# A change to a kernel

A Trainium2 kernel in raw Bass. Each change is traced through the code before it is run; then its result is given, and at the end why.

## The inputs

From the reference program:

~~~python
kernel_name = 'mk_seq_postln_d1_jaxref_r4_cb6094'
_drawn_inputs = setup_inputs
def setup_inputs(seed: int=0):
    np.random.seed(seed)
    _w = jnp.asarray
    def _L0_attn_setup():
        import jax, jax.numpy as jnp
        import numpy as np
        B, T, D = (4, 1024, 256)
        def _rmsnorm(y, w):
            return y * jax.lax.rsqrt(jnp.mean(y * y, axis=-1, keepdims=True) + 1e-06) * w
        key = jax.random.key(seed)
        ks = jax.random.split(key, 6)
        std = np.sqrt(2.0 / D).astype(np.float32)
        return {'x': jax.random.normal(ks[0], (B, T, D), dtype=jnp.float32), 'Wr': jax.random.normal(ks[1], (D, D), dtype=jnp.float32) * std, 'Wk': jax.random.normal(ks[2], (D, D), dtype=jnp.float32) * std, 'Wv': jax.random.normal(ks[3], (D, D), dtype=jnp.float32) * std, 'Wo': jax.random.normal(ks[4], (D, D), dtype=jnp.float32) * std, 'decay': jnp.ones((D,), dtype=jnp.float32) * 0.99, 'ln_w': jnp.ones((D,), dtype=jnp.float32)}
    _L0_attn_in = _L0_attn_setup()
    def _L0_ffn_setup():
        import jax, jax.numpy as jnp
        import numpy as np
        def _binarize(w):
            alpha = jax.lax.stop_gradient(jnp.mean(jnp.abs(w), axis=1, keepdims=True))
            bw = alpha * jnp.sign(w)
            return w + jax.lax.stop_gradient(bw - w)
        key = jax.random.key(seed)
        k1, k2, k3, k4, k5 = jax.random.split(key, 5)
        D, H = (256, 1024)
        x = jax.random.normal(k1, (64, 196, D), dtype=jnp.float32)
        w1 = jax.random.normal(k2, (H, D), dtype=jnp.float32) * 0.02
        b1 = jax.random.normal(k3, (H,), dtype=jnp.float32) * 0.02
        w2 = jax.random.normal(k4, (D, H), dtype=jnp.float32) * 0.02
        b2 = jax.random.normal(k5, (D,), dtype=jnp.float32) * 0.02
        return {'x': x, 'w1': w1, 'b1': b1, 'w2': w2, 'b2': b2}
    _L0_ffn_in = _L0_ffn_setup()
    _d = {'L0_attn_x': _L0_attn_in['x'], 'L0_attn_Wr': _L0_attn_in['Wr'], 'L0_attn_Wk': _L0_attn_in['Wk'], 'L0_attn_Wv': _L0_attn_in['Wv'], 'L0_attn_Wo': _L0_attn_in['Wo'], 'L0_attn_decay': _L0_attn_in['decay'], 'L0_attn_ln_w': _L0_attn_in['ln_w'], 'L0_ffn_w1': _L0_ffn_in['w1'], 'L0_ffn_b1': _L0_ffn_in['b1'], 'L0_ffn_w2': _L0_ffn_in['w2'], 'L0_ffn_b2': _L0_ffn_in['b2']}
    _x0 = _d['L0_attn_x']
    _d['L0_attn_x'] = jax.random.normal(jax.random.fold_in(jax.random.key(seed), 1), (8, 2048, 256), dtype=_x0.dtype)
    del _x0
    return _d
def setup_inputs(seed=0):
    import zlib
    import numpy as np
    out = dict(_drawn_inputs(seed))
    spreads = {'L0_attn_decay': (0.9900000095367432, 0.2), 'L0_attn_ln_w': (1.0, 0.2)}
    factors = {'L0_ffn_b1': 8.0, 'L0_ffn_b2': 2.923}
    for name, (base, spread) in spreads.items():
        noise = np.random.default_rng([zlib.crc32(name.encode()), seed]).standard_normal(out[name].shape)
        drawn = base * np.exp(spread * noise) if base else spread * noise
        out[name] = jnp.asarray(drawn.astype(out[name].dtype))
    for name, factor in factors.items():
        out[name] = (out[name] * factor).astype(out[name].dtype)
    return out
~~~

## The kernel

This version passes the check below. Parts that the changes do not touch are left out, as marked.

~~~python
import concourse.bass as bass
from concourse import mybir
from contextlib import ExitStack
P = 128
def postln_layer_kernel(nc, x, Wr, Wk, Wv, Wo, decay, ln_w, w1, b1, w2, b2, out):
    fp32, fp16, bf16 = mybir.dt.float32, mybir.dt.float16, mybir.dt.bfloat16
    ALU, ACT, AX = mybir.AluOpType, mybir.ActivationFunctionType, mybir.AxisListType
    B, T, D = x.shape
    H = w1.shape[0]
    CH = 512
    CPB = T // CH
    NCH = B * CPB
    TT = CH // P
    DC = D // P
    HC = H // P
# ... lines 16 to 27 left out
    with ctx:
# ... lines 29 to 48 left out
        decay_f = sb("decay_f", [P, DC, CH])
        clip_g = sb("clip_g", [P, DC, T])
# ... lines 51 to 53 left out
        w1_in = sb("w1_in", [P, HC, D])
        w2_in = sb("w2_in", [P, DC, H])
        w1_sgn = sb("w1_sgn", [P, HC, D], fp16)
        w2_sgn = sb("w2_sgn", [P, DC, H], fp16)
# ... lines 58 to 72 left out
        r_tanh = sb("r_tanh", [P, DC, CH])
        k_sb = sb("k_sb", [P, DC, CH])
        kvg = sb("kvg", [P, DC, CH])
        state = [sb(f"state{n}", [P, DC, CH]) for n in range(2)]
        y = sb("y", [P, DC, CH])
        y_hi = sb("y_hi", [P, DC, CH], fp16)
        y_lo = sb("y_lo", [P, DC, CH], fp16)
# ... lines 80 to 83 left out
        y_sq = sb("y_sq", [P, DC, CH])
        y_sqs = sb("y_sqs", [P, CH])
        ms = sb("ms", [P, TT])
# ... lines 87 to 97 left out
        hid = sb("hid", [P, HC, CH])
        hid_hi = sb("hid_hi", [P, HC, CH], fp16)
        hid_lo = sb("hid_lo", [P, HC, CH], fp16)
        z_t = sb("z_t", [P, DC, CH])
# ... lines 102 to 113 left out
        ps_o = ctx.enter_context(nc.psum_tensor("ps_o", [P, 2, CH], fp32))
        ps_f = ctx.enter_context(nc.psum_tensor("ps_f", [P, 2, CH], fp32))
        ps_r = ctx.enter_context(nc.psum_tensor("ps_r", [P, 3, CH], fp32))
        ps_s = ctx.enter_context(nc.psum_tensor("ps_s", [P, CH], fp32))
        f1_bank = [ps_f[:, 0, :], ps_f[:, 1, :], ps_r[:, 2, :]]
        NF = len(f1_bank)
# ... lines 120 to 129 left out
        s_wo_in, s_w1_in, s_w2_in = (sem(n) for n in ("wo_in_s", "w1_in_s", "w2_in_s"))
# ... lines 131 to 133 left out
        s_setup_pe, s_setup_ev, s_setup_v, s_setup_a = (sem(n) for n in ("setup_pe", "setup_ev", "setup_v", "setup_a"))
        s_sgn, s_sgn2, s_wcopy, s_ready = sem("sgn_s"), sem("sgn2_s"), sem("wcopy_s"), sem("weights_ready_s")
        s_winv, s_wscl, s_proj_hi, s_alpha = sem("winv_s"), sem("wscl_s"), sem("proj_hi_s"), sem("alpha_s")
        s_clip = sem("clip_s")
# ... lines 138 to 141 left out
        s_xtmp = sem("xtmp_s")
        s_tx, s_xh, s_xl, s_xt = sem("tx_s"), sem("xh_s"), sem("xl_s"), sem("xt_s")
        s_proj, s_r, s_kg, s_kvg = sem("proj_s"), sem("r_s"), sem("kg_s"), sem("kvg_s")
        s_scan, s_y, s_ysq, s_ysqs = sem("scan_s"), sem("y_s"), sem("ysq_s"), sem("ysqs_s")
# ... lines 146 to 149 left out
        s_o, s_ms, s_rms, s_u = sem("o_s"), sem("ms_s"), sem("rms_s"), sem("u_s")
# ... lines 151 to 154 left out
        s_f1, s_gelu, s_hh, s_hl = sem("f1_s"), sem("gelu_s"), sem("hh_s"), sem("hl_s")
# ... lines 156 to 172 left out
        def tile_groups(left):
            n = HC // 2 if left > 2 else 1
            return [slice(h, h + n) for h in range(0, HC, n)]
        POOL_TILES = [1, 3]
        ACT_TILES = [h for h in range(HC) if h not in POOL_TILES]
        quarter = [slice(0, HC // 4), slice(HC // 4, HC // 2)]
        block = ctx.enter_context(nc.Block())
        @block.sync
        def _(sp):
# ... lines 182 to 193 left out
            sp.dma_start(w1_in[:, :, :], w1.rearrange("(c p) d -> p c d", p=P)).then_inc(s_w1_in, 16)
            sp.dma_start(w2_in[:, :, :], w2.rearrange("(c p) h -> p c h", p=P)).then_inc(s_w2_in, 16)
            load(2, 0, 2)
            load(3, 0, 3)
            def transpose(dst, src):
                return sp.dma_start(dst[:, :, :, :, :].rearrange("p s tt dc t -> p (s tt dc) t"),
                                    src[:, :, :, :].rearrange("p s tt d -> p (s tt d)"), transpose=True)
# ... lines 201 to 220 left out
        def _(pe):
            def transposes(dst, src, c):
                for tt in range(TT):
                    for dc in range(DC):
                        last = nc.tensor.transpose(banks(dst)[:, tt, dc * P:(dc + 1) * P],
                                                   src[:, tt, dc * P:(dc + 1) * P], ident[:, :])
                return last
            def TX(c, b, j, first=False, slot=0):
# ... lines 229 to 232 left out
                transposes(x_bank[slot][:, 0:DC, :], x_in[j], c).then_inc(s_tx, 1)
            def R(c, first, looped=True, ecs=range(DC), slot=0, ms=range(3)):
                if looped:
                    pe.wait_ge(s_xt, 16 * c - 16)
                pe.wait_ge(s_xh, c + 1)
                pe.wait_ge(s_xl, c + 1)
                for ec in ecs:
                    for m in ms:
                        if m == 0 and (ec or slot):
                            pe.wait_ge(s_kg, DC * c + ec)
                        if m == 1 and (ec or slot):
                            pe.wait_ge(s_kvg, DC * c + ec)
                        if m == 2 and (ec or not first):
                            pe.wait_ge(s_r, DC * c + ec)
                        if m == 2 and not ec and looped:
                            pe.wait_ge(s_gelu, HC * c - 2 * HC + 6)
                        if first and not ec:
                            pe.wait_ge(s_setup_ev, m + 1)
                        n = 0
                        for w, xx in ((proj_hi, x_split[slot][0]), (proj_hi, x_split[slot][1]),
                                      (proj_lo, x_split[slot][0])):
                            for dc in range(DC):
                                last = nc.tensor.matmul(ps_r[:, m, :], w[:, m, dc, ec * P:(ec + 1) * P],
                                                        xx[:, :, dc, :], start=(n == 0), stop=(n == 3 * DC - 1))
                                n += 1
                        last.then_inc(s_proj, 1)
            def O(c, k, last_chunk=False):
                dst = o_last if last_chunk else o_tok
                pe.wait_ge(s_ysqs, c + 1)
                for tt in range(TT):
                    last = nc.tensor.matmul(ps_s[:, tt:tt + 1], y_sqs[:, tt * P:(tt + 1) * P], ones_col[:, :],
                                            start=True, stop=True)
                last.then_inc(s_sums, 1)
                pe.wait_ge(s_yh, c + 1)
                pe.wait_ge(s_yl, c + 1)
                if k >= 2 and not last_chunk:
                    pe.wait_ge(s_zadd, c - 1)
                elif k == 1:
                    pe.wait_ge(s_wcopy, 4)
                for tt in range(TT):
                    n = 0
                    for dc in range(DC):
                        for yy, w in ((y_hi, wo_hi), (y_hi, wo_lo), (y_lo, wo_hi)):
                            last = nc.tensor.matmul(dst[:, tt, :], yy[:, dc, tt * P:(tt + 1) * P], w[:, dc, :],
                                                    start=(n == 0), stop=(n == 3 * DC - 1))
                            n += 1
                last.then_inc(s_o, 1)
            def T1(c, j, first):
                pe.wait_ge(s_x1, TT * c + TT)
                if not first:
                    pe.wait_ge(s_gelu, HC * c)
                transposes(ps_f[:, :, :], res[j], c).then_inc(s_t1, 1)
            def F1(c, left, tiles=range(HC), moved=False):
                if moved:
                    pe.wait_ge(s_x1t, 16 * c + 16)
                pe.wait_ge(s_x1h, c + 1)
                pe.wait_ge(s_x1l, c + 1)
                for hc in tiles:
                    if hc == 0 and moved:
                        pe.wait_ge(s_gelu, HC * c)
                    if hc == NF - 1:
                        pe.wait_ge(s_r, DC * c + DC * min(left, 2))
                    if hc >= NF:
                        pe.wait_ge(s_gelu, HC * c + hc - NF + 1)
                    for dc in range(DC):
                        for n, xx in enumerate((x1_hi, x1_lo)):
                            last = nc.tensor.matmul(f1_bank[hc % NF], w1T[:, dc, hc * P:(hc + 1) * P],
                                                    xx[:, :, dc, :], start=(dc == 0 and n == 0),
                                                    stop=(dc == DC - 1 and n == 1))
                    last.then_inc(s_f1, 1)
            def sum_xbound(c):
                pe.wait_ge(s_xmax, c + 1)
                nc.tensor.matmul(ps_bounds[:, DC:DC + 1], ones_16[:, :], bounds_16[:, DC:DC + 1], start=True,
                                 stop=True).then_inc(s_xbounds, 1)
            def sum_bounds(c, left):
                pe.wait_ge(s_ysq, 2 * c + 2)
                if left > 3:
                    pe.wait_ge(s_xtmp, c + 2)
                nc.tensor.matmul(ps_bounds[:, 0:DC], ones_16[:, :], bounds_16[:, 0:DC], start=True,
                                 stop=True).then_inc(s_bounds, 1)
            def sum_wmax(dst, m, n, maxima):
                pe.wait_ge(s_wmax, maxima)
                nc.tensor.matmul(dst, ones_16[:, :], w_max_16[:, m:m + n], start=True,
                                 stop=True).then_inc(s_wsum, 1)
            def F2(c, left, groups):
# ... lines 318 to 322 left out
                for tiles in groups:
                    for dc in range(DC):
                        for hc in tiles:
# ... lines 326 to 354 left out
            def w1_transposes():
                pe.wait_ge(s_sgn, 1)
                pe.wait_ge(s_setup_v, 2)
                for dc in range(DC):
                    bank = ps_f[:, dc, :].bitcast(fp16)
                    for hc in range(HC):
                        last = nc.tensor.transpose(bank[:, hc * P:(hc + 1) * P],
                                                   w1_sgn[:, hc, dc * P:(dc + 1) * P], ident16[:, :])
                last.then_inc(s_setup_pe, 1)
            def w2_transposes():
                pe.wait_ge(s_sgn2, 1)
                pe.wait_ge(s_u, TT)
                for half in range(2):
                    bank = ps_o[:, half, :].bitcast(fp16)
                    for h4 in range(HC // 2):
                        for dc in range(DC):
                            hc = half * (HC // 2) + h4
                            last = nc.tensor.transpose(bank[:, h4 * D + dc * P:h4 * D + (dc + 1) * P],
                                                       w2_sgn[:, dc, hc * P:(hc + 1) * P], ident16[:, :])
                last.then_inc(s_setup_pe, 1)
            def prologue():
                pe.wait_ge(s_ident, 2)
                TX(0, 0, 0, True)
                sum_xbound(0)
                for n in range(3):
# ... lines 380 to 382 left out
                    else:
                        pe.wait_ge(s_xtmp, 1)
                    sum_wmax(ps_wmax[:, n:n + 1], n, 1, n + 1)
                for n in range(3 * TT):
                    nc.tensor.transpose(ps_f[:, 1, 0:P], ident[:, :], ident[:, :])
                R(0, True, looped=False, ecs=(0,), ms=range(2))
                pe.wait_ge(s_wscl, 3)
                sum_xbound(1)
                R(0, True, looped=False, ecs=(0,), ms=(2,))
                pe.wait_ge(s_setup_ev, 3)
                wo_transposes()
                sum_wmax(ps_womax, 3, 2, 5)
                TX(1, 0, 1, True, slot=1)
                R(0, True, looped=False, ecs=(1,))
# ... lines 397 to 408 stand in the diff
                pe.wait_ge(s_xtmp, 3)
                sum_wmax(ps_wmax[:, 5:6], 5, 1, 6)
                F1(0, NCH, range(NF))
                pe.wait_ge(s_ready, 2)
                sum_bounds(1, 0)
                F1(0, NCH, range(NF, HC))
                w2_transposes()
                O(1, 1)
                pe.wait_ge(s_ms, 2)
                sum_xbound(3)
            def step(i, b, j, left):
                if left > 2:
                    R(i + 2, False)
                if left > 2:
                    F2(i, left, (range(0, HC // 2), range(HC // 2, HC)))
                else:
                    F2(i, left, (range(0, 1), range(1, 2)))
                if left == 2:
                    T1(i + 1, (j + 1) % CPB, False)
                if left < 3:
                    F2(i, left, [range(h, h + 2) for h in range(2, HC, 2)])
                if left > 1:
                    F1(i + 1, left - 1, range(0, 2), left > 2)
                T2(i)
                if left > 2:
                    pe.wait_ge(s_ms, i + 2)
                    sum_bounds(i + 2, left)
                    F1(i + 1, left - 1, range(2, 3), True)
                    mid = HC - 2 if left > 3 else HC // 2 + 1
                    F1(i + 1, left - 1, range(3, mid), True)
                    O(i + 2, 2, last_chunk=left == 3)
                    F1(i + 1, left - 1, range(mid, HC - 1), True)
                    if left > 4:
                        pe.wait_ge(s_ms, i + 3)
                        sum_xbound(i + 4)
                    F1(i + 1, left - 1, range(HC - 1, HC), True)
                elif left > 1:
                    F1(i + 1, left - 1, range(2, HC))
            steps_of(pe, prologue, step)
        @block.scalar
        def _(act):
            def xh(c, j, slot=0):
                act.wait_ge(s_tx, c + 1)
                act.wait_ge(s_xscl, c + 1)
                nc.scalar.activation(flat(x_split[slot][0]), banks(x_bank[slot][:, 0:DC, :]), ACT.Copy,
                                     scale=x_scl[:, j, 0:1]).then_inc(s_xh, 1)
            def r_gates(c, j, ecs=range(DC)):
                act.wait_ge(s_xun, c + 1)
                for ec in ecs:
                    act.wait_ge(s_proj, 6 * c + 3 * ec + 3)
                    nc.scalar.activation(r_tanh[:, ec, :], ps_r[:, 2, :], ACT.Tanh,
                                         scale=x_scl[:, j, 4:5]).then_inc(s_r, 1)
            def ysq(c, ecs=range(DC)):
                for ec in ecs:
                    act.wait_ge(s_y, 2 * c + ec + 1)
                    nc.scalar.activation(y_sq[:, ec, :], y[:, ec, :], ACT.Square,
                                         accum_out=bounds[:, ec:ec + 1]).then_inc(s_ysq, 1)
            def yh(c):
                act.wait_ge(s_yscl, c + 1)
                nc.scalar.activation(y_hi[:, :, :], y[:, :, :], ACT.Copy, scale=y_scl[:, :]).then_inc(s_yh, 1)
# ... lines 469 to 480 left out
            def gelu(c, tiles=range(HC)):
                for hc in tiles:
                    act.wait_ge(s_f1, HC * c + hc + 1)
                    nc.scalar.activation(hid[:, hc, :], f1_bank[hc % NF], ACT.Gelu,
                                         bias=b1c[:, hc:hc + 1],
                                         scale=f1_scale[:, hc:hc + 1]).then_inc(s_gelu, 1)
# ... lines 487 to 496 left out
            def hh(c, part):
                act.wait_ge(s_gelu, HC * c + part.stop)
# ... lines 499 to 509 left out
            nc.scalar.activation(dec_c[:, 1, :], dec_c[:, 0, :], ACT.Sigmoid).then_inc(s_setup_a, 1)
            act.wait_ge(s_setup_v, 1)
            nc.scalar.activation(dec_c[:, 2, :], dec_c[:, 1, :], ACT.Ln).then_inc(s_setup_a, 1)
            xh(0, 0)
            for n in range(3):
                act.wait_ge(s_setup_pe, n + 1)
                act.wait_ge(s_wscl, n + 1)
                nc.scalar.activation(proj_hi[:, n].rearrange("p c e -> p (c e)"), proj_bank[n], ACT.Copy,
                                     scale=w_scl[:, n:n + 1]).then_inc(s_proj_hi, 1)
            def clip_table(n):
                cols = slice(n * CH, (n + 1) * CH)
                for dc in range(DC):
                    nc.scalar.activation(clip_g[:, dc, cols], steps[:, cols], ACT.Exp, bias=log_clip[:, :],
                                         scale=dec_c[:, 2, dc:dc + 1]).then_inc(s_setup_a, 1)
            def wo_split_hi():
                act.wait_ge(s_setup_pe, 4)
                act.wait_ge(s_lnw, 1)
# ... lines 527 to 532 stand in the diff
                    nc.scalar.activation(abs_w1[:, hc, :], w1_in[:, hc, :], ACT.Abs,
                                         accum_out=alpha1[:, hc:hc + 1]).then_inc(s_alpha, 1)
            def alphas2():
                act.wait_ge(s_w2_in, 16)
                for dc in range(DC):
                    nc.scalar.activation(abs_w2[:, dc, :], w2_in[:, dc, :], ACT.Abs,
                                         accum_out=alpha2[:, dc:dc + 1]).then_inc(s_alpha, 1)
            def w1_copies():
                act.wait_ge(s_setup_pe, 5)
                for dc in range(DC):
                    nc.scalar.activation(w1T[:, dc, :], ps_f[:, dc, :].bitcast(fp16), ACT.Copy).then_inc(s_wcopy, 1)
            def w2_copies():
                act.wait_ge(s_setup_pe, 6)
                for half in range(2):
                    dst = w2T[:, half * 4:half * 4 + 4, :].rearrange("p a d -> p (a d)")
                    nc.scalar.activation(dst, ps_o[:, half, :].bitcast(fp16), ACT.Copy).then_inc(s_wcopy, 1)
            def prologue():
                act.wait_ge(s_setup_a, 2)
                act.wait_ge(s_const, 1)
                clip_table(0)
                r_gates(0, 0, (0,))
                wo_split_hi()
# ... lines 555 to 572 stand in the diff
                yh(1)
                gelu(0, range(NF, HC))
                w2_copies()
                act.wait_ge(s_ready, 2)
                hh(0, tile_groups(NCH)[0])
                act.wait_ge(s_alpha, HC + DC + 1)
            def step(i, b, j, left):
                if left > 2:
                    r_gates(i + 2, (j + 2) % CPB, (0,))
                    x1h_rows(i + 1, (j + 1) % CPB)
                    hh(i, tile_groups(left)[1])
                    r_gates(i + 2, (j + 2) % CPB, (1,))
                elif left > 1:
                    x1h(i + 1, 2)
                if left > 3:
                    xh_rows(i + 3, (j + 3) % CPB)
                if left > 2:
                    ysq(i + 2, (0,))
                zt(i)
                if left > 2:
                    ysq(i + 2, (1,))
                if left > 3:
                    gelu(i + 1, range(0, 3))
                    yh(i + 2)
                    gelu(i + 1, range(3, HC - 2))
                    hh(i + 1, tile_groups(left - 1)[0])
                    gelu(i + 1, range(HC - 2, HC))
                    norm2(i, j)
                elif left > 1:
                    if left > 2:
                        gelu(i + 1, range(0, 3))
                        yh(i + 2)
                        gelu(i + 1, range(3, 4))
                    for part in tile_groups(left - 1):
                        if part.start > 3 or left == 2:
                            gelu(i + 1, range(part.start, part.stop))
# ... lines 609 to 614 left out
        def _(dve):
            def xmax(c, b, j):
                dve.wait_ge(s_x_in[j], 16 * b + 16)
                nc.vector.tensor_reduce(bounds[:, DC:DC + 1], x_in[j][:, :, :], AX.XY, ALU.max,
                                        apply_absolute_value=True).then_inc(s_xmax, 1)
            def xl(c, j, slot=0):
                dve.wait_ge(s_xh, c + 1)
                nc.vector.scalar_tensor_tensor(out=flat(x_split[slot][1]), in0=banks(x_bank[slot][:, 0:DC, :]),
                                               scalar=x_scl[:, j, 0:1], in1=flat(x_split[slot][0]), op0=ALU.mult,
                                               op1=ALU.subtract).then_inc(s_xl, 1)
            def take_xbound(c, j):
                dve.wait_ge(s_xbounds, c + 1)
                nc.vector.tensor_scalar(x_scl[:, j, 1:2], ps_bounds[:, DC:DC + 1], TINY, 1.0 / TOP, ALU.max,
                                        ALU.mult).then_inc(s_xtmp, 1)
            def take_bounds(c):
                dve.wait_ge(s_bounds, c + 1)
                nc.vector.tensor_reduce(y_q[:, 0:1], ps_bounds[:, 0:DC], AX.X, ALU.add).then_inc(s_yq, 1)
                dve.wait_ge(s_yq, c + 1)
                nc.vector.tensor_scalar(y_q[:, 1:2], y_q[:, 0:1], 1.0 / YTOP ** 2, TINY, ALU.mult,
                                        ALU.max).then_inc(s_yq2, 1)
            def kvs(c, j, ec):
                dve.wait_ge(s_xun, c + 1)
                dve.wait_ge(s_proj, 6 * c + 3 * ec + 1)
                nc.vector.scalar_tensor_tensor(out=k_sb[:, ec, :], in0=ps_r[:, 0, :], scalar=x_scl[:, j, 2:3],
                                               in1=clip_g[:, ec, j * CH:(j + 1) * CH], op0=ALU.mult,
                                               op1=ALU.mult).then_inc(s_kg, 1)
                dve.wait_ge(s_proj, 6 * c + 3 * ec + 2)
                dve.wait_ge(s_kg, DC * c + ec + 1)
                nc.vector.scalar_tensor_tensor(out=kvg[:, ec, :], in0=ps_r[:, 1, :], scalar=x_scl[:, j, 3:4],
                                               in1=k_sb[:, ec, :], op0=ALU.mult,
                                               op1=ALU.mult).then_inc(s_kvg, 1)
            def scans(c, j, ec):
                dve.wait_ge(s_kvg, DC * c + ec + 1)
                dve.wait_ge(s_r, DC * c + ec + 1)
                first = state[(j + 1) % 2][:, ec, CH - 1:CH] if j % CPB else 0.0
                nc.vector.tensor_tensor_scan(state[j % 2][:, ec, :], decay_f[:, ec, :], kvg[:, ec, :], first,
                                             ALU.mult, ALU.add).then_inc(s_scan, 1)
                dve.wait_ge(s_scan, 2 * c + ec + 1)
                nc.vector.scalar_tensor_tensor(out=y[:, ec, :], in0=r_tanh[:, ec, :], scalar=1.0,
                                               in1=state[j % 2][:, ec, :], op0=ALU.add,
                                               op1=ALU.mult).then_inc(s_y, 1)
            def yl(c):
                dve.wait_ge(s_yh, c + 1)
                nc.vector.scalar_tensor_tensor(out=y_lo[:, :, :], in0=y[:, :, :], scalar=y_scl[:, :],
                                               in1=y_hi[:, :, :], op0=ALU.mult,
                                               op1=ALU.subtract).then_inc(s_yl, 1)
            def mean_sq(c):
                dve.wait_ge(s_sums, c + 1)
                nc.vector.tensor_scalar(ms[:, :], ps_s[:, 0:TT], 1.0 / D, 4.0 * EPS_RMS, ALU.mult,
                                        ALU.add).then_inc(s_ms, 1)
            def residual1(c, j, src=o_tok):
                dve.wait_ge(s_rms, c + 1)
                dve.wait_ge(s_o, c + 1)
                for tt in range(TT):
                    nc.vector.scalar_tensor_tensor(out=u[:, tt, :], in0=src[:, tt, :], scalar=rms[:, tt:tt + 1],
# ... lines 670 to 679 left out
            def norm1(c, b, j):
                dve.wait_ge(s_urstd, c + 1)
                dve.wait_ge(s_stored[j], 16 * b + 16)
                for tt in range(TT):
                    nc.vector.tensor_scalar(res[j][:, tt, :], u[:, tt, :], u_mv[:, tt, 0:1], u_rstd[:, tt:tt + 1],
                                            ALU.subtract, ALU.mult).then_inc(s_x1, 1)
            def xl_rows(c, j):
                dve.wait_ge(s_xh, c + 1)
                nc.vector.scalar_tensor_tensor(out=x_st[:, 1], in0=x_in[j][:, :, :], scalar=x_scl[:, j, 0:1],
                                               in1=x_st[:, 0], op0=ALU.mult, op1=ALU.subtract).then_inc(s_xl, 1)
            def x1l_rows(c, j):
                dve.wait_ge(s_x1h, c + 1)
                nc.vector.scalar_tensor_tensor(out=x1_st[:, 1], in0=res[j][:, :, :], scalar=X1S,
                                               in1=x1_st[:, 0], op0=ALU.mult, op1=ALU.subtract).then_inc(s_x1l, 1)
            def x1l(c):
                dve.wait_ge(s_x1h, c + 1)
                nc.vector.scalar_tensor_tensor(out=flat(x1_lo), in0=banks(ps_f[:, :, :]), scalar=X1S,
                                               in1=flat(x1_hi), op0=ALU.mult,
                                               op1=ALU.subtract).then_inc(s_x1l, 1)
            def hl(c, part, tail=None):
# ... lines 700 to 705 left out
                nc.vector.scalar_tensor_tensor(out=hid_lo[:, part, :], in0=hid[:, part, :], scalar=hid_scale[:, :],
                                               in1=hid_hi[:, part, :], op0=ALU.mult,
                                               op1=ALU.subtract).then_inc(s_hl, part.stop - part.start)
# ... lines 709 to 711 left out
            def zstats(c, j, between=None):
# ... lines 713 to 715 left out
                if between is not None:
                    mean_sq(between)
# ... lines 718 to 723 left out
            def link(ins):
                done[0] += 1
                ins.then_inc(chain, 1)
                dve.wait_ge(chain, done[0])
            def proj_scale(n):
# ... lines 729 to 731 left out
                link(nc.vector.tensor_scalar(w_inv[:, n:n + 1], ps_wmax[:, n:n + 1], TINY, 1.0 / TOP, ALU.max, ALU.mult))
                nc.vector.reciprocal(w_scl[:, n:n + 1], w_inv[:, n:n + 1]).then_inc(s_wscl, 1)
            xmax(0, 0, 0)
            dve.wait_ge(s_decay_in, 16)
            dve.wait_ge(s_setup_a, 1)
            nc.vector.tensor_scalar_max(dec_c[:, 1, :], dec_c[:, 1, :], CLIP_DEC).then_inc(s_setup_v, 1)
# ... lines 738 to 743 left out
            xl(0, 0)
            for n in range(3):
                dve.wait_ge(s_proj_hi, n + 1)
                nc.vector.scalar_tensor_tensor(out=proj_lo[:, n].rearrange("p c e -> p (c e)"), in0=proj_bank[n],
                                               scalar=w_scl[:, n:n + 1],
                                               in1=proj_hi[:, n].rearrange("p c e -> p (c e)"), op0=ALU.mult,
                                               op1=ALU.subtract).then_inc(s_setup_ev, 1)
# ... lines 751 to 757 left out
            def wo_scale():
                dve.wait_ge(s_wsum, 4)
                link(nc.vector.tensor_scalar_max(w_max[:, 3:5], ps_womax, TINY_ROOT))
                link(nc.vector.tensor_scalar(w_max[:, 3:4], w_max[:, 3:4], w_max[:, 4:5], 1.0 / TOP, ALU.mult,
                                             ALU.mult))
                nc.vector.tensor_copy(wo_inv[:, :], w_max[:, 3:4])
                link(nc.vector.reciprocal(w_scl[:, 3:4], w_max[:, 3:4]))
                nc.vector.tensor_scalar(lnw_scl[:, :], lnw_c[:, :], w_scl[:, 3:4], None, ALU.mult).then_inc(s_lnw, 1)
            def wo_split_lo():
                dve.wait_ge(s_wo_hi, DC)
                for dc in range(DC):
                    last = nc.vector.scalar_tensor_tensor(out=wo_lo[:, dc, :], in0=ps_f[:, 1, dc * D:(dc + 1) * D],
# ... lines 770 to 780 stand in the diff
                                                    in1=b1c[:, :], op0=ALU.mult, op1=ALU.max))
                link(nc.vector.tensor_tensor(hid_bound[:, 1, :], hid_bound[:, 0, :], alpha1[:, :], ALU.add))
                nc.vector.tensor_reduce(w_max[:, 5:6], hid_bound[:, 1, :], AX.X, ALU.max).then_inc(s_wmax, 1)
                nc.vector.tensor_scalar_mul(f1_scale[:, :], alpha1[:, :], 1.0 / (D * X1S)).then_inc(s_ready, 1)
            def hidden_scale():
                dve.wait_ge(s_wsum, 5)
                link(nc.vector.tensor_scalar_max(w_max[:, 5:6], ps_wmax[:, 5:6], TINY))
                link(nc.vector.reciprocal(w_scl[:, 5:6], w_max[:, 5:6]))
                nc.vector.tensor_scalar_mul(hid_scale[:, :], w_scl[:, 5:6], HTOP).then_inc(s_ready, 1)
                nc.vector.tensor_scalar(alpha2[:, :], alpha2[:, :], w_max[:, 5:6], 1.0 / (H * HTOP), ALU.mult,
                                        ALU.mult).then_inc(s_alpha, 1)
            def prologue():
                xmax(1, 0, 1)
                wo_maxima()
                take_xbound(1, 1)
                dve.wait_ge(s_clip, DC)
                kvs(0, 0, 0)
                wo_scale()
                scans(0, 0, 0)
                xl(1, 1, slot=1)
# ... lines 801 to 826 stand in the diff
                dve.wait_ge(s_clip, 4 * DC)
            def step(i, b, j, left):
                parts = tile_groups(left)
                if left > 1:
                    residual1(i + 1, (j + 1) % CPB, o_tok if left > 2 else o_last)
                if left > 3:
                    take_xbound(i + 3, (j + 3) % CPB)
                if left == 2:
                    for part in parts[:2]:
                        hl(i, part, 0)
                if left > 1:
                    ustats(i + 1)
                if left > 2:
                    kvs(i + 2, (j + 2) % CPB, 0)
                if left > 1:
                    norm1(i + 1, b + (j + 1) // CPB, (j + 1) % CPB)
                if left > 2:
# ... lines 844 to 847 left out
                    scans(i + 2, (j + 2) % CPB, 0)
                    kvs(i + 2, (j + 2) % CPB, 1)
                    scans(i + 2, (j + 2) % CPB, 1)
                elif left > 1:
                    for part in parts[2:5]:
                        hl(i, part, 0)
                    x1l(i + 1)
# ... lines 855 to 858 left out
                if left > 2:
                    take_bounds(i + 2)
                zadd(i, j)
                if left > 2:
                    yl(i + 2)
                zstats(i, j, i + 2 if left > 2 else None)
                if left > 4:
                    xmax(i + 4, b + 1, j)
# ... lines 867 to 871 left out
        def _(pool):
            def scales(c, j):
                pool.wait_ge(s_xtmp, c + 1)
# ... lines 875 to 885 left out
            def ysqs(c):
                pool.wait_ge(s_ysq, 2 * c + 2)
                nc.gpsimd.tensor_tensor(y_sqs[:, :], y_sq[:, 0, :], y_sq[:, 1, :], ALU.add).then_inc(s_ysqs, 1)
            def root_rms(c):
                pool.wait_ge(s_ms, c + 1)
                nc.gpsimd.tensor_tensor(root[:, :], ms[:, :], neg_half[:, :], ALU.pow).then_inc(s_root, 1)
# ... lines 892 to 901 left out
            def hh_odd(c, part):
                pool.wait_ge(s_gelu, HC * c + part.stop)
# ... lines 904 to 932 left out
            pool.wait_ge(s_setup_v, 1)
            for dc in range(DC):
                nc.gpsimd.tensor_scalar(decay_f[:, dc, :], steps[:, 0:CH], 0.0, dec_c[:, 1, dc:dc + 1],
# ... lines 936 to 939 left out
            def clip_min(n):
                for dc in range(DC):
                    pool.wait_ge(s_setup_a, 3 + DC * n + dc)
                    nc.gpsimd.tensor_scalar(clip_g[:, dc, n * CH:(n + 1) * CH], clip_g[:, dc, n * CH:(n + 1) * CH],
                                            1.0, 1.0, ALU.min, ALU.mult).then_inc(s_clip, 1)
            def prologue():
                clip_min(0)
                scales(1, 1)
                unscales(1, 1)
                clip_min(1)
                y_scale(0)
# ... lines 951 to 965 stand in the diff
                    unscales(i + 3, (j + 3) % CPB)
                if left > 1:
                    root_u(i + 1)
                if left > 2:
                    y_scale(i + 2)
                    y_unscale(i + 2)
                if left > 2:
                    ysqs(i + 2)
                if left > 2:
                    root_rms(i + 2)
                if left in (2, 3):
                    for h in POOL_TILES:
                        hh_odd(i + 1, slice(h, h + 1))
# ... lines 979 to 1001 left out
~~~

## The check

Each version is built for the chip and then run in the instruction-level simulator with its race detector on. The run must end, and the outputs must be finite and agree with the reference within bounds. A version can fail by a data race, a semaphore race, a deadlock, NaN or inf, wrong values, a read of memory that it has not written, or a refusal by the build. The simulator fills memory that was never written with NaN and refuses most reads of bytes that still belong to an earlier tile.

## Change 1, to the kernel above

~~~diff
--- before.py
+++ after.py
@@ -397,12 +397,11 @@
                 R(1, False, looped=False, ecs=(0,), slot=1)
                 pe.wait_ge(s_xtmp, 2)
                 sum_bounds(0, 0)
-                pe.wait_ge(s_setup_v, 2)
+                w1_transposes()
+                R(1, False, looped=False, ecs=(1,), slot=1)
                 O(0, 0)
                 pe.wait_ge(s_ms, 1)
                 sum_xbound(2)
-                w1_transposes()
-                R(1, False, looped=False, ecs=(1,), slot=1)
                 TX(2, 0, 2)
                 pe.wait_ge(s_wcopy, 2)
                 T1(0, 0, True)
@@ -527,6 +526,9 @@
                 for dc in range(DC):
                     nc.scalar.activation(wo_hi[:, dc, :], ps_f[:, 1, dc * D:(dc + 1) * D], ACT.Copy,
                                          scale=lnw_scl[:, dc:dc + 1]).then_inc(s_wo_hi, 1)
+            def signs(src, dst, landed, done_s):
+                act.wait_ge(landed, 16)
+                nc.scalar.activation(dst[:, :, :], src[:, :, :], ACT.Sign).then_inc(done_s, 1)
             def alphas1():
                 act.wait_ge(s_w1_in, 16)
                 for hc in range(HC):
@@ -555,18 +557,20 @@
                 xh(1, 1, slot=1)
                 clip_table(1)
                 r_gates(0, 0, (1,))
+                signs(w1_in, w1_sgn, s_w1_in, s_sgn)
                 ysq(0)
-                alphas1()
                 r_gates(1, 1, (0,))
                 yh(0)
-                alphas2()
+                w1_copies()
+                r_gates(1, 1, (1,))
                 clip_table(2)
                 clip_table(3)
-                w1_copies()
-                r_gates(1, 1, (1,))
+                alphas1()
+                alphas2()
+                ysq(1)
                 xh(2, 2)
                 x1h(0, 1)
-                ysq(1)
+                signs(w2_in, w2_sgn, s_w2_in, s_sgn2)
                 nc.scalar.activation(warm[:, :], ones_col[:, :], ACT.Gelu)
                 act.wait_ge(s_ready, 1)
                 gelu(0, range(NF))
@@ -770,11 +774,6 @@
                                                           scalar=lnw_scl[:, dc:dc + 1], in1=wo_hi[:, dc, :],
                                                           op0=ALU.mult, op1=ALU.subtract)
                 last.then_inc(s_setup_v, 1)
-            def sign(src, dst, landed, done_s):
-                dve.wait_ge(landed, 16)
-                link(nc.vector.tensor_scalar(dst[:, :, :], src[:, :, :], 0.0, None, ALU.is_lt))
-                nc.vector.scalar_tensor_tensor(out=dst[:, :, :], in0=src[:, :, :], scalar=0.0, in1=dst[:, :, :],
-                                               op0=ALU.is_gt, op1=ALU.subtract).then_inc(done_s, 1)
             def hidden_bound():
                 dve.wait_ge(s_alpha, HC + DC)
                 link(nc.vector.scalar_tensor_tensor(out=hid_bound[:, 0, :], in0=b1c[:, :], scalar=-1.0,
@@ -801,26 +800,24 @@
                 kvs(0, 0, 1)
                 scans(0, 0, 1)
                 wo_split_lo()
-                xmax(2, 0, 2)
                 take_bounds(0)
                 dve.wait_ge(s_clip, 2 * DC)
                 kvs(1, 1, 0)
+                xmax(2, 0, 2)
                 yl(0)
-                sign(w1_in, w1_sgn, s_w1_in, s_sgn)
+                scans(1, 1, 0)
+                kvs(1, 1, 1)
                 mean_sq(0)
-                scans(1, 1, 0)
+                scans(1, 1, 1)
                 take_xbound(2, 2)
                 residual1(0, 0)
                 ustats(0)
                 hidden_bound()
-                kvs(1, 1, 1)
                 norm1(0, 0, 0)
-                scans(1, 1, 1)
-                x1l(0)
                 xl(2, 2)
                 hidden_scale()
+                x1l(0)
                 take_bounds(1)
-                sign(w2_in, w2_sgn, s_w2_in, s_sgn2)
                 yl(1)
                 mean_sq(1)
                 xmax(3, 0, 3)
@@ -951,15 +948,15 @@
                 y_unscale(0)
                 ysqs(0)
                 root_rms(0)
-                clip_min(2)
-                clip_min(3)
                 scales(2, 2)
                 unscales(2, 2)
                 root_u(0)
+                clip_min(2)
                 y_scale(1)
                 y_unscale(1)
                 ysqs(1)
                 root_rms(1)
+                clip_min(3)
             def step(i, b, j, left):
                 if left > 3:
                     scales(i + 3, (j + 3) % CPB)
~~~

### Trace

1. The diff, in order.
- PE prologue: the bare `pe.wait_ge(s_setup_v, 2)` goes. `w1_transposes()` (writes `ps_f` banks 0 and 1) and `R(1, ..., ecs=(1,))` (writes `ps_r`) move ahead of `O(0, 0)` (writes `ps_s` and the `o_tok` bank).
- ACT: new `signs`, one `ACT.Sign` per weight tensor, writing `w1_sgn` / `w2_sgn` and raising `s_sgn` / `s_sgn2`.
- ACT prologue: `w1_copies` and `r_gates(1, 1, (1,))` move ahead of `clip_table(2)`. The alphas come after `clip_table(3)`. `ysq(1)` moves ahead of `xh(2, 2)`, and `signs(w2_in...)` follows `x1h`.
- DVE: `sign` is removed. `xmax(2)`, `kvs(1,1,1)`, `scans(1,1,1)`, `x1l(0)` and `hidden_scale` are reordered.
- Pool: `clip_min(2)` and `clip_min(3)` move later.

2. Does the removed wait expose `wo_lo`? `w1_transposes` has `pe.wait_ge(s_setup_v, 2)` and is now ahead of `O(0, 0)` on the same queue. `s_setup_v` is raised first by the `CLIP_DEC` instruction and second by `wo_split_lo`. The wait still covers the read of `wo_lo` and also DVE's read of `ps_f` bank 1. This closes.

3. Sign on ACT. The source is SBUF fp32 and the destination SBUF fp16. For positive, negative and zero inputs the old pair gave 1-0, 0-1 and 0-0, which is what a sign function gives. `act.wait_ge(landed, 16)` covers the DMA. `s_sgn` gets one increment and PE waits for 1; `s_sgn2` is the same. The removed DVE `link` calls carry their own count in `done[0]`, so the later values stay consistent.

4. Could the PE move deadlock? `R(1, ec 1)` needs `s_kg` 3 and `s_kvg` 3, both from `kvs(1,1,0)`, and `s_r` 3 from `r_gates(1,1,(0,))`. `kvs(1,1,0)` needs `s_clip` 4, which comes from Pool's `clip_min(1)`, ahead of everything that was moved. `w1_transposes` needs `s_sgn` 1, which ACT gives before `ysq(0)`. `w1_copies` needs `s_setup_pe` 5, and `r_gates(1,1,(1,))` needs `s_proj` 12; PE reaches both before `O(0, 0)`. No cycle appears.

5. DVE's next stretch. `kvs(1,1,1)` needs `s_proj` 10 and 11, raised before `O(0,0)`. `mean_sq(0)` needs `s_sums` 1 from `O(0,0)`, which waits on `s_ysqs` 1 from Pool after `y_scale(0)`, fed by `take_bounds(0)`. `scans(1,1,1)` needs `s_r` 4. `hidden_bound` needs `s_alpha` 10: ACT's tables and alphas wait only for loaded data. This closes without a cycle.

6. The tail. `hidden_scale` now precedes `x1l(0)`. It needs `s_wsum` 5 from `sum_wmax(ps_wmax[:, 5:6]...)`, which PE issues before `F1(0, NCH, range(NF))`, the consumer of `s_x1l`. `xl(2,2)` needs `s_xh` 3; ACT reaches `xh(2,2)` after `ysq(1)`, whose `s_y` 4 comes from the earlier `scans(1,1,1)`. `take_bounds(1)` follows `x1l(0)`, and PE's `sum_bounds(1, 0)` follows that `F1`. The order holds.

7. Pool. `clip_min(2)` waits for `s_setup_a` 7 and 8, `clip_min(3)` for 9 and 10. The DVE prologue ends on `dve.wait_ge(s_clip, 4 * DC)` = 8 before any `kvs(2)`. The chunk 1 kvs needs only columns CH to 2CH, covered by `s_clip` 4.

8. Overwrites of `y` and `bounds`. `scans(1,1,0)` writes `y[:, 0]` after `yl(0)`, which waited for `s_yh` 1, so ACT's read by `yh(0)` is over. `ysq(1, ec 0)` writes `bounds[:, 0:1]` after `s_y` 3, and DVE raised that after `take_bounds(0)`, which waited for `s_bounds` 1. Both are ordered.

9. Overwrite of `y_sq`. Pool's `ysqs(0)` reads `y_sq[:, 0, :]` and `y_sq[:, 1, :]`, and raises `s_ysqs` to 1. `ysq(1)` writes the same single buffer, and its only wait is `act.wait_ge(s_y, 2 * c + ec + 1)`. What puts the write after Pool's read? In the old order ACT had already passed `r_gates(1,1,(1,))` on `s_proj` 12, and PE issued that `R` after `O(0,0)`, which begins `pe.wait_ge(s_ysqs, c + 1)`. `xh(2,2)`, waiting for `s_tx` 3, came after `O(0,0)` as well.

10. The new order, ec = 0, taken source by source.
- ACT, `yh(0)`: `s_yscl` 1 comes from Pool's `y_scale(0)`, ahead of `ysqs(0)`.
- ACT, `w1_copies`: `s_setup_pe` 5 now precedes `O(0,0)` on PE.
- ACT, `r_gates(1,1,(1,))`: `s_proj` 12 also precedes `O(0,0)`.
- ACT, `clip_table` and the alphas: nothing from Pool's `ysqs`.
- `s_y` 3: from `scans(1,1,0)`. Before it DVE waited on `s_bounds` 1, `s_clip` 4, `s_xun` 2, `s_proj` 8, `s_x_in[2]`, `s_yh` 1, `s_kvg` 3 and `s_r` 3. `mean_sq(0)`, whose `s_sums` depends on `s_ysqs`, now comes after `scans(1,1,0)`.

No path leads from `ysqs(0)` finishing to this write.

11. For ec = 1, `s_y` 4 follows `mean_sq(0)`, then `s_sums` 1, then `s_ysqs` 1, so that half is ordered. In the steps, `R(i + 2)` follows `O(i + 1)` on PE, so `r_gates(i + 2)` restores the link before `ysq(i + 2)`. The hole is at chunk 1, ec 0 alone. The tables and alphas on ACT probably give Pool enough time for the right values, but the overview page of the Trainium skill has engines as independent streams that synchronise only through semaphores, so elapsed time orders nothing.

12. Other places. `ps_s`: `sum_xbound(2)` stays behind `s_ms` 1, and `sum_bounds(1,0)` behind `s_ready` 2. Whether `abs_w1` shares memory with another buffer stands in lines left out.

13. Weighing. No deadlock, illegal operand or wrong sign was found. The fault is the unordered pair on `y_sq[:, 0, :]`: Pool reads it in `ysqs(0)` while ACT may write it in `ysq(1)`. It arose when both `O(0,0)` and `mean_sq(0)` moved behind the events that ACT waits for. The race detector is expected to report it in the prologue, before any output is compared.

Verdict before the run: it fails with a data race (chance of passing: 7 in 100).

### Result

The version failed with a data race.

~~~text
RaceCondition: Single-core race (core 0)
WRITE(y_sq) without proper synchronization with prior op READ(y_sq) which is Pool instruction #31, but this WRITE is only synchronized with Pool instructions through #28.
Prior Instruction I-3661 :  PL TensorTensor wait:S[ysq_s]>=2 out=[dt.float32@y_sqs_set:[[512, 128], [1, 512]]] in=[dt.float32@y_sq_set:[[1024, 128], [1, 512]], dt.float32@y_sq_set+512:[[1024, 128], [1, 512]]] op=AluOpType.add  update:S[ysqs_s]++1
Current Instruction I-2135 : ACT Activation wait:S[y_s]>=3 out=[dt.float32@y_sq_set:[[1024, 128], [1, 512]], dt.float32@bounds_set:[[3, 128], [1, 1]]] in=[dt.float32@y_set:[[1024, 128], [1, 512]], 0, 1, 0] func=ActivationFunctionType.Square  update:S[ysq_s]++1
~~~

## Trying a fix

Steps 9 and 10 found this fault. READ(y_sq), Pool #31 with ysq_s>=2, is `ysqs(0)`; the ACT WRITE with y_s>=3 is `ysq(1)` at ec 0, synchronized with Pool only through #28. The repair must supply ACT with the completion of `ysqs(0)`, `s_ysqs` 1, before this write.

~~~diff
--- before.py
+++ after.py
@@ -568,4 +568,5 @@
                 alphas1()
                 alphas2()
+                act.wait_ge(s_ysqs, 1)
                 ysq(1)
                 xh(2, 2)
~~~

`ysqs(0)` raises `s_ysqs` to 1 when its reads are done, so both halves of `ysq(1)` follow them. Its printed inputs come from `ysq(0)`, earlier on ACT, and `yh(0)`, also earlier there, has already passed `s_yscl` 1 from `y_scale(0)`, behind which Pool has only `y_unscale(0)` ahead of `ysqs(0)`, so no cycle appears, and no count changes. Later chunks keep the link through `O` and `R`. What remains is a second fault hidden so far, likeliest where `abs_w1` or `abs_w2` may share memory in left-out lines; that risk looks moderate. Chance of passing: 83 in 100.

The patched version passed the check.

The pass confirms that the added wait closes the race and that the check finds no second fault behind it; the patched version was not run on a chip. It cures the fault, and adds no order beyond the need, since the ec 1 half was already ordered. It gives up the overlap of `ysq(1)` at ec 0 with `ysqs(0)`. `act.wait_ge(s_ysqs, c)` inside `ysq` would be another place. The worry over `abs_w1` and `abs_w2` was a guess at left-out lines.

## Why change 1 failed

The rule is the one from the Trainium skill's overview page: engines run in parallel and order only through semaphores. The added wait names the increment attached to the reading instruction itself.

Before the change the write was protected indirectly: ACT came to it through `w1_copies()`, `r_gates(1, 1, (1,))` and `xh(2, 2)`, which needed PE work issued after `O(0, 0)`, and DVE ran `mean_sq(0)` before `scans(1, 1, 0)`.

On a chip. The same order is missing there. If ACT arrives early, Pool sums chunk 1 squares into chunk 0's mean. Whether it does depends on timing; not run.

The trace in hindsight. The verdict before the run was right, by the right cause. Steps 9 and 10 decided it, and they hold: the message confirms the pair they name.

Recounted and correct: `s_proj` 10, 11, 12, `s_setup_a` 7 to 10, `s_alpha` 10, `s_clip` 4 and 8. Step 13 is incomplete: besides `O(0,0)` and `mean_sq(0)`, the move of `ysq(1)` ahead of `xh(2, 2)` also removed a link, though step 9 had listed it. Beside the old links that step 9 names, `w1_copies` on `s_setup_pe` 5 was another, since PE then issued `w1_transposes()` after `O(0, 0)`. Step 1 speaks of one `o_tok` bank, but the four outputs `dst[:, tt, :]` of 256 fp32 columns take 4 KiB per partition, which is two banks; the verdict does not turn on it.

Step 12's `ps_s` remark rests on where `ps_bounds` lies, and step 8's on how `bounds_16` relates to `bounds`; both are left out. The first run stopped at the race and left the later work untested. The patched version ran to the end and passed, which agrees with the findings of no deadlock and of a right sign on ACT.

To carry over. When a reordering moves work on several engines around a single-buffered tile, list for each rewrite the old reader on another engine and retrace every wait that carried its completion; here at least four indirect links to `s_ysqs` (`w1_copies`, `r_gates(1, 1, (1,))`, `xh(2, 2)` and `mean_sq(0)`) went at once.
